# A change to a kernel

A Trainium2 kernel in Tile for eight cores. Each change is traced through the code before it is run; then its result is given, and at the end why.

## The inputs

From the reference program:

~~~python
kernel_name = 'mk_sandwich_d1_jaxref_r4_695eff'
~~~

The reference program's inputs, by name, type and shape, before any split over the cores:

~~~text
L0_attn_x: bfloat16 [16, 1024, 256]
L0_attn_Wq: bfloat16 [128, 128]
L0_attn_Wk: bfloat16 [128, 128]
L0_attn_Wv: bfloat16 [128, 128]
L0_attn_Wo: bfloat16 [256, 128]
L0_attn_bo: bfloat16 [256]
L0_ffn_cn_w1: bfloat16 [256, 256]
L0_ffn_cn_b1: bfloat16 [256]
L0_ffn_cn_w2: bfloat16 [256, 128]
L0_ffn_cn_b2: bfloat16 [128]
L0_ffn_cn_w3: bfloat16 [128, 64]
L0_ffn_cn_b3: bfloat16 [64]
L0_ffn_cn_w4: bfloat16 [64, 1]
L0_ffn_cn_b4: bfloat16 [1]
L0_ffn_gc_w1: bfloat16 [256, 128]
L0_ffn_gc_b1: bfloat16 [128]
L0_ffn_gc_w2: bfloat16 [128, 64]
L0_ffn_gc_b2: bfloat16 [64]
L0_ffn_gc_w3: bfloat16 [64, 1]
L0_ffn_gc_b3: bfloat16 [1]
L0_ffn_adaptive_range: bfloat16 [1]
~~~

## The kernel

This version passes the check below.

~~~python
import concourse.bass as bass
import concourse.tile as tile
from concourse import mybir
BF = mybir.dt.bfloat16
F32 = mybir.dt.float32
I32 = mybir.dt.int32
ACTF = mybir.ActivationFunctionType
ALU = mybir.AluOpType
AX = mybir.AxisListType
EPS = 1e-5
NB = 2
NT = 8
SAFE_SCORE = 72.0
def input_shard_spec() -> dict[str, tuple]:
    return {"L0_attn_x": (("core_a", "core_b", "hbm"), None, None)}
class Slots:
    def __init__(self, n):
        self.ends = [[0.0] for _ in range(n)]
    def when(self):
        return self.ends[0][0]
    def take(self):
        self.ends.pop(0)
        self.ends.append([float("inf")])
        return self.ends[-1]
class Kernel:
    def __init__(self, tc, ins, out):
        self.tc, self.nc, self.ins, self.out = tc, tc.nc, ins, out
        self.slot = None
    def load_inputs(self):
        nc, ins, cst = self.nc, self.ins, self.cst
        src = ins["L0_attn_x"]
        self.x = [cst.tile([128, NT, 256], BF, name=f"x{b}") for b in range(NB)]
        view = [src[b].rearrange("(p j) f -> p j f", j=NT) for b in range(NB)]
        piece = lambda eng, b, h: eng.dma_start(out=self.x[b][:, 4 * h:4 * h + 4, :], in_=view[b][:, 4 * h:4 * h + 4, :])
        self.w_raw = {}
        for n in ("Wk", "Wq", "Wv"):
            self.w_raw[n] = cst.tile([128, 128], BF, name=f"raw_{n}")
        weight = lambda eng, n: eng.dma_start(out=self.w_raw[n][:], in_=ins["L0_attn_" + n][:, :])
        piece(nc.sync, 0, 0)
        weight(nc.scalar, "Wk")
        weight(nc.scalar, "Wq")
        weight(nc.sync, "Wv")
        piece(nc.sync, 0, 1)
        piece(nc.sync, 1, 0)
        piece(nc.sync, 1, 1)
    def load_weights(self):
        nc, ins, cst = self.nc, self.ins, self.cst
        t = cst.tile([128, 2, 128], BF, name="raw_Wo")
        nc.sync.dma_start(out=t[:], in_=ins["L0_attn_Wo"].rearrange("(m p) f -> p m f", p=128))
        self.w_raw["Wo"] = t
        self.bo_raw = cst.tile([1, 256], BF, name="bo_raw")
        nc.sync.dma_start(out=self.bo_raw[:], in_=ins["L0_attn_bo"][:].unsqueeze(0))
        ld = nc.sync
        f = lambda n: ins["L0_ffn_" + n]
        self.w1 = cst.tile([128, 2, 256], BF, name="w1")
        ld.dma_start(out=self.w1[:], in_=f("cn_w1").rearrange("(k p) m -> p k m", p=128))
        self.w2 = cst.tile([128, 2, 128], BF, name="w2")
        ld.dma_start(out=self.w2[:], in_=f("cn_w2").rearrange("(k p) m -> p k m", p=128))
        self.w3 = cst.tile([128, 64], BF, name="w3")
        ld.dma_start(out=self.w3[:], in_=f("cn_w3")[:, :])
        self.g1 = cst.tile([128, 2, 128], BF, name="g1")
        ld.dma_start(out=self.g1[:], in_=f("gc_w1").rearrange("(k p) m -> p k m", p=128))
        self.g2 = cst.tile([128, 64], BF, name="g2")
        ld.dma_start(out=self.g2[:], in_=f("gc_w2")[:, :])
        self.w4c = cst.tile([64, 2], BF, name="w4c")
        ld.dma_start(out=self.w4c[:, 0:1], in_=f("cn_w4")[:, :])
        ld.dma_start(out=self.w4c[:, 1:2], in_=f("gc_w3")[:, :])
        self.bias_bf = cst.tile([128, 8], BF, name="bias_bf")
        nc.gpsimd.memset(self.bias_bf[:], 0.0)
        with nc.allow_non_contiguous_dma("bias columns, a few hundred elements"):
            for k in range(2):
                ld.dma_start(out=self.bias_bf[:, k:k + 1], in_=f("cn_b1")[128 * k:128 * k + 128].unsqueeze(1))
            ld.dma_start(out=self.bias_bf[:, 2:3], in_=f("cn_b2")[:].unsqueeze(1))
            ld.dma_start(out=self.bias_bf[:64, 3:4], in_=f("cn_b3")[:].unsqueeze(1))
            ld.dma_start(out=self.bias_bf[:, 4:5], in_=f("gc_b1")[:].unsqueeze(1))
            ld.dma_start(out=self.bias_bf[:64, 5:6], in_=f("gc_b2")[:].unsqueeze(1))
        self.scal_bf = cst.tile([128, 4], BF, name="scal_bf")
        for i, n in enumerate(("cn_b4", "gc_b3", "adaptive_range")):
            ld.dma_start(out=self.scal_bf[:, i:i + 1], in_=f(n)[:].unsqueeze(0).to_broadcast([128, 1]))
    def constants(self):
        nc, cst = self.nc, self.cst
        for name, dt in (("ident", BF), ("identf", F32)):
            t = cst.tile([128, 128], dt, name=name)
            nc.gpsimd.memset(t[:], 0.0)
            nc.gpsimd.affine_select(out=t[:], in_=t[:], compare_op=ALU.not_equal, fill=1.0, base=0,
                                    pattern=[[-1, 128]], channel_multiplier=1)
            setattr(self, name, t)
        self.half = cst.tile([128, 16], F32, name="half")
        nc.gpsimd.memset(self.half[:], -0.5)
        self.eps = cst.tile([128, 1], F32, name="eps")
        nc.gpsimd.memset(self.eps[:], EPS)
        self.kmask = cst.tile([128, 4], F32, name="kmask")
        nc.vector.tensor_reduce(out=self.kmask[:], in_=self.identf[:].rearrange("p (j m d) -> p m j d", j=4, m=4),
                                axis=AX.XY, op=ALU.add)
    def value_pads(self, b, eng):
        eng.memset(self.vp[b][:], 0.0)
        eng.memset(self.vp[b][:, :, :, 8:9], 1.0)
    def constants2(self):
        nc, cst = self.nc, self.cst
        self.hsel = cst.tile([128, 16], BF, name="hsel")
        with nc.allow_low_precision("zeros and ones"):
            nc.vector.tensor_reduce(out=self.hsel[:], in_=self.identf[:].rearrange("p (h d) -> p h d", d=8),
                                    axis=AX.X, op=ALU.add)
        self.sel = cst.tile([128, 4, 144], BF, name="sel")
        nc.gpsimd.memset(self.sel[:], 0.0)
        rows = self.ident[:].rearrange("p (j r) -> p j r", j=4)
        for m in range(4):
            nc.gpsimd.tensor_copy(self.sel[:, m, 0:128].rearrange("p (j m d) -> p j m d", j=4, m=4)[:, :, m, :],
                                  rows[:, :, 0:8])
            nc.gpsimd.tensor_copy(self.sel[:, m, 128:144].rearrange("p (j m) -> p j m", j=4)[:, :, m:m + 1],
                                  rows[:, :, 8:9])
        self.ones = cst.tile([128, 128], BF, name="ones")
        nc.gpsimd.memset(self.ones[:], 1.0)
        self.row0 = cst.tile([128, 128], BF, name="row0")
        nc.gpsimd.memset(self.row0[:], 0.0)
        nc.gpsimd.memset(self.row0[0:1, :], 1.0)
        self.bo = cst.tile([128, 256], BF, name="bo")
        nc.gpsimd.memset(self.bo[:], 0.0)
        s = cst.tile([1, 2], F32, name="bo_sum")
        nc.vector.tensor_reduce(out=s[:, 0:1], in_=self.bo_raw[:], axis=AX.X, op=ALU.add)
        nc.vector.tensor_scalar(out=s[:, 1:2], in0=s[:, 0:1], scalar1=-1.0 / 256, scalar2=None, op0=ALU.mult)
        nc.vector.tensor_scalar(out=self.bo[0:1, :], in0=self.bo_raw[:], scalar1=s[:, 1:2], scalar2=None, op0=ALU.add)
    def constants3(self):
        nc, cst = self.nc, self.cst
        self.cmat = cst.tile([128, 3, 256], BF, name="cmat")
        nc.gpsimd.memset(self.cmat[:, 0:2, :], -1.0 / 256)
        nc.gpsimd.memset(self.cmat[:, 2, :], 1.0 / 256)
        for k in range(2):
            nc.vector.tensor_scalar(out=self.cmat[:, k, 128 * k:128 * k + 128], in0=self.identf[:], scalar1=-1.0 / 256,
                                    scalar2=None, op0=ALU.add)
        nc.vector.tensor_scalar(out=self.cmat[:, 2, 128:256], in0=self.identf[:], scalar1=-1.0, scalar2=1.0 / 256,
                                op0=ALU.mult, op1=ALU.add)
        self.bias = cst.tile([128, 8], F32, name="bias")
        nc.vector.tensor_copy(self.bias[:], self.bias_bf[:])
        self.scal = cst.tile([128, 4], F32, name="scal")
        nc.vector.tensor_scalar(out=self.scal[:, 0:2], in0=self.scal_bf[:, 0:2], scalar1=0.5, scalar2=None, op0=ALU.mult)
        self.sign = cst.tile([128, 1], F32, name="sign")
        nc.gpsimd.memset(self.sign[0:64, :], 1.0)
        nc.gpsimd.memset(self.sign[64:128, :], -1.0)
        nc.vector.tensor_scalar(out=self.scal[:, 2:3], in0=self.scal_bf[:, 2:3], scalar1=0.7, scalar2=None, op0=ALU.mult)
        nc.vector.tensor_scalar(out=self.scal[:, 3:4], in0=self.scal_bf[:, 2:3], scalar1=0.3, scalar2=self.sign[:],
                                op0=ALU.mult, op1=ALU.mult)
        self.w4 = cst.tile([64, 2, 128], BF, name="w4")
        nc.vector.tensor_copy(self.w4[:], self.w4c[:].unsqueeze(2).to_broadcast([64, 2, 128]))
    def transposed_weights(self, names):
        nc, cst = self.nc, self.cst
        for n in names:
            ps = self.s_tile()
            psb = ps[:, 0:64].bitcast(BF)
            nc.tensor.transpose(psb, self.w_raw[n][:], self.ident[:])
            t = cst.tile([128, 128], BF, name=f"{n}T")
            nc.scalar.copy(t[:], psb)
            setattr(self, n + "T", t)
    def transposed_wo(self):
        nc, cst = self.nc, self.cst
        ps = self.misc_tile()
        psb = ps[:, 0:128].bitcast(BF)
        for m in range(2):
            nc.tensor.transpose(psb[:, 128 * m:128 * m + 128], self.w_raw["Wo"][:, m, :], self.ident[:])
        s = cst.tile([128, 2], F32, name="wo_sum")
        nc.vector.tensor_reduce(out=s[:, 0:1], in_=psb, axis=AX.X, op=ALU.add)
        nc.vector.tensor_scalar(out=s[:, 1:2], in0=s[:, 0:1], scalar1=-1.0 / 256, scalar2=None, op0=ALU.mult)
        self.WoT = cst.tile([128, 256], BF, name="WoT")
        nc.vector.tensor_scalar(out=self.WoT[:], in0=psb, scalar1=s[:, 1:2], scalar2=None, op0=ALU.add)
    def s_tile(self):
        return self.ps.tile([128, 1024], F32, name="S", tag="S", bufs=3)
    def misc_tile(self):
        return self.ps.tile([128, 512], F32, name="misc", tag="misc", bufs=1)
    def rstd(self, out, var):
        nc = self.nc
        n = var.shape[1]
        tmp = self.sm.tile([128, 8], F32, name="ve", tag="ve", bufs=4)
        nc.gpsimd.tensor_scalar(out=tmp[:, 0:n], in0=var, scalar1=1.0, scalar2=EPS, op0=ALU.mult, op1=ALU.add)
        nc.gpsimd.tensor_tensor(out=out, in0=tmp[:, 0:n], in1=self.half[:, 0:n], op=ALU.pow)
    def moments(self, b, half, tiles=range(4), mv=None):
        nc, sm = self.nc, self.sm
        if mv is None:
            mv = sm.tile([128, 4, 2], F32, name="mv", tag="mv", bufs=4)
        for i in tiles:
            st = sm.tile([128, 6], F32, name="st", tag="st", bufs=6)
            nc.vector.bn_stats(out=st[:], in_=self.x[b][:, 4 * half + i, :])
            nc.vector.bn_aggr(out=mv[:, i, :], in_=st[:])
        return mv
    def scales(self, mv, on_act=False):
        nc, sm = self.nc, self.sm
        rs = sm.tile([128, 4], F32, name="rs", tag="rs", bufs=4)
        if on_act:
            ln = sm.tile([128, 4], F32, name="lnv", tag="lnv", bufs=2)
            nc.scalar.activation(out=ln[:], in_=mv[:, :, 1], func=ACTF.Ln, bias=self.eps[:])
            nc.scalar.activation(out=rs[:], in_=ln[:], func=ACTF.Exp, scale=-0.5)
        else:
            self.rstd(rs[:], mv[:, :, 1])
        return rs
    def normed(self, b, half, mv, rs):
        xl = self.wk.tile([128, 4, 128], BF, name="xl", tag="xl", bufs=2)
        for i in range(4):
            self.nc.vector.tensor_scalar(out=xl[:, i, :], in0=self.x[b][:, 4 * half + i, 0:128], scalar1=mv[:, i, 0:1],
                                         scalar2=rs[:, i:i + 1], op0=ALU.subtract, op1=ALU.mult)
        return xl
    def to_features(self, b, half, xl, psum):
        nc = self.nc
        ps = psum()
        psb = ps[:, 0:256].bitcast(BF)
        for i in range(4):
            nc.tensor.transpose(psb[:, 128 * i:128 * i + 128], xl[:, i, :], self.ident[:])
        nc.vector.tensor_copy(self.lT[b][:, 512 * half:512 * half + 512], psb)
    def keys(self, b, half, psum):
        nc = self.nc
        c = slice(512 * half, 512 * half + 512)
        ps = psum()
        nc.tensor.matmul(ps[:, 0:512], lhsT=self.WkT[:], rhs=self.lT[b][:, c], start=True, stop=True)
        nc.vector.tensor_scalar(out=self.kT[b][:, 0, c], in0=ps[:, 0:512], scalar1=self.kmask[:, 0:1], scalar2=None, op0=ALU.mult)
        kt = self.att.tile([128, 512], BF, name="kt", tag="kt", bufs=4)
        nc.vector.tensor_copy(kt[:], ps[:, 0:512])
        return kt
    def key_mask(self, b, half, kt, ms):
        c = slice(512 * half, 512 * half + 512)
        for m in ms:
            self.nc.vector.tensor_scalar(out=self.kT[b][:, m, c], in0=kt[:], scalar1=self.kmask[:, m:m + 1], scalar2=None,
                                         op0=ALU.mult)
    def queries(self, b, half, psum, on_act=False):
        nc = self.nc
        c = slice(512 * half, 512 * half + 512)
        ps = psum()
        nc.tensor.matmul(ps[:, 0:512], lhsT=self.WqT[:], rhs=self.lT[b][:, c], start=True, stop=True)
        if on_act:
            nc.scalar.copy(self.qT[b][:, c], ps[:, 0:512])
        else:
            nc.vector.tensor_copy(self.qT[b][:, c], ps[:, 0:512])
    def value_rows(self, b, half, psum):
        nc = self.nc
        ps = psum()
        for i in range(4):
            t = 4 * half + i
            nc.tensor.matmul(ps[:, 128 * i:128 * i + 128], lhsT=self.lT[b][:, 128 * t:128 * t + 128], rhs=self.WvT[:],
                             start=True, stop=True)
        nc.vector.tensor_copy(self.vp[b][:, 4 * half:4 * half + 4, :, 0:8],
                              ps[:, 0:512].rearrange("p (t h d) -> p t h d", t=4, h=16))
    def norms(self, b, half, kt, psum):
        nc = self.nc
        c = slice(512 * half, 512 * half + 512)
        sqs = []
        for src in (self.qT[b][:, c], kt[:]):
            sq = self.wk.tile([128, 512], BF, name="sq", tag="sq", bufs=4)
            nc.gpsimd.tensor_tensor(out=sq[:], in0=src, in1=src, op=ALU.mult)
            sqs.append(sq)
            yield
        yield
        for dst, sq in enumerate(sqs):
            ps = psum()
            nc.tensor.matmul(ps[0:16, 0:512], lhsT=self.hsel[:], rhs=sq[:], start=True, stop=True)
            nc.vector.tensor_reduce(out=self.nrm[b][:, dst, half:half + 1], in_=ps[0:16, 0:512], axis=AX.X, op=ALU.max)
            yield
    def bound(self, b, psum):
        nc, sm = self.nc, self.sm
        mx = sm.tile([16, 3], F32, name="mx", tag="mx", bufs=2)
        nc.vector.tensor_reduce(out=mx[:, 0:2], in_=self.nrm[b][:], axis=AX.X, op=ALU.max)
        nc.vector.tensor_tensor(out=mx[:, 2:3], in0=mx[:, 0:1], in1=mx[:, 1:2], op=ALU.mult)
        yield
        ps = psum()
        nc.tensor.transpose(ps[0:1, 0:16], mx[:, 2:3], self.identf[0:16, 0:16])
        top = sm.tile([1, 1], F32, name="top", tag="top", bufs=2)
        nc.vector.tensor_reduce(out=top[:], in_=ps[0:1, 0:16], axis=AX.X, op=ALU.max)
        ok = sm.tile([1, 1], F32, name="ok", tag="ok", bufs=2)
        nc.vector.tensor_scalar(out=ok[:], in0=top[:], scalar1=(4.0 * SAFE_SCORE) ** 2, scalar2=None, op0=ALU.is_le)
        if b == 0:
            self.ok0 = ok
        else:
            nc.vector.tensor_tensor(out=self.flag[:], in0=ok[:], in1=self.ok0[:], op=ALU.mult)
    def attention_steps(self, b, qh):
        return [(b, qh, m, kt) for m in range(4) for kt in range(NT)]
    def scores(self, step):
        nc = self.nc
        b, qh, m, kt = step
        es = []
        for pair in range(2):
            s = self.s_tile()
            for i in range(2):
                j = 2 * pair + i
                r = slice(32 * j, 32 * j + 32)
                nc.tensor.matmul(s[:, 512 * i:512 * i + 512], lhsT=self.kT[b][r, m, 128 * kt:128 * kt + 128],
                                 rhs=self.qT[b][r, 512 * qh:512 * qh + 512], start=True, stop=True)
            e = self.wk.tile([128, 1024], BF, name="E", tag="E", bufs=10)
            nc.scalar.activation(out=e[:], in_=s[:], func=ACTF.Exp, scale=0.25)
            es.append(e)
        return es
    def values(self, step, es):
        nc = self.nc
        b, qh, m, kt = step
        if kt == 0:
            self.acc = self.ps.tile([128, 512], F32, name="acc", tag="acc", bufs=1)
        for j in range(4):
            nc.tensor.matmul(self.acc[32 * j:32 * j + 32, :], lhsT=self.vp[b][:, kt, 4 * j + m, :],
                             rhs=es[j // 2][:, 512 * (j % 2):512 * (j % 2) + 512], start=kt == 0, stop=kt == NT - 1)
        if kt == NT - 1:
            nc.vector.tensor_copy(self.A[b][:, m, 512 * qh:512 * qh + 512], self.acc[:])
            self.stored.add((b, qh, m))
    def post(self, b, qh, psum):
        def until(gen, n):
            for _ in range(n):
                next(gen, None)
        last = None
        for i in range(4):
            gen = self.post_tile(b, 4 * qh + i, psum)
            until(gen, 2)
            yield
            if last is not None:
                until(last, 1)
                yield
            until(gen, 1)
            yield
            until(gen, 3)
            yield
            last = gen
        yield
        until(last, 1)
        yield
    def post_tile(self, b, t, psum):
        nc, sm, wk, note = self.nc, self.sm, self.wk, self.note
        mvy = sm.tile([128, 2], F32, name="mvy", tag="mvy", bufs=4)
        ry = sm.tile([128, 1], F32, name="ry", tag="ry", bufs=4)
        mvx = sm.tile([128, 2], F32, name="mvx", tag="mvx", bufs=4)
        rx = sm.tile([128, 1], F32, name="rx", tag="rx", bufs=4)
        c = slice(128 * t, 128 * t + 128)
        yield "PE"
        ps = psum()
        for m in range(4):
            nc.tensor.matmul(ps[:, 0:144], lhsT=self.A[b][:, m, c], rhs=self.sel[:, m, :], start=m == 0, stop=m == 3)
        rc = sm.tile([128, 16], F32, name="rc", tag="rc", bufs=4)
        nc.vector.reciprocal(rc[:], ps[:, 128:144])
        at = wk.tile([128, 16, 8], BF, name="at", tag="at", bufs=4)
        nc.vector.tensor_tensor(out=at[:], in0=ps[:, 0:128].rearrange("p (h d) -> p h d", d=8),
                                in1=rc[:].unsqueeze(2).to_broadcast([128, 16, 8]), op=ALU.mult)
        note("PE", 0.5, "DVE", 0.45)
        yield "PE"
        ps = psum()
        psb = ps[:, 0:64].bitcast(BF)
        nc.tensor.transpose(psb, at[:].rearrange("p h d -> p (h d)"), self.ident[:])
        aT = wk.tile([128, 128], BF, name="aT", tag="aT", bufs=4)
        nc.vector.tensor_copy(aT[:], psb)
        note("PE", 0.11, "DVE", 0.13)
        yield "PE"
        ps = psum()
        nc.tensor.matmul(ps[:, 0:256], lhsT=aT[:], rhs=self.WoT[:], start=True, stop=False)
        nc.tensor.matmul(ps[:, 0:256], lhsT=self.row0[:], rhs=self.bo[:], start=False, stop=True)
        st = sm.tile([128, 6], F32, name="st", tag="st", bufs=6)
        nc.vector.bn_stats(out=st[:], in_=ps[:, 0:256])
        nc.vector.bn_aggr(out=mvy[:], in_=st[:])
        self.rstd(ry[:], mvy[:, 1:2])
        note("PE", 0.4, "DVE", 0.52, "Pool", 0.75, held=True)
        slot = self.slot
        yield "DVE"
        nc.vector.scalar_tensor_tensor(out=self.x2[b][:, t, :], in0=ps[:, 0:256], scalar=ry[:],
                                       in1=self.x[b][:, t, :], op0=ALU.mult, op1=ALU.add)
        st = sm.tile([128, 6], F32, name="st", tag="st", bufs=6)
        nc.vector.bn_stats(out=st[:], in_=self.x2[b][:, t, :])
        nc.vector.bn_aggr(out=mvx[:], in_=st[:])
        self.rstd(rx[:], mvx[:, 1:2])
        note("DVE", 1.0, "Pool", 0.75, release=slot)
        yield "DVE"
        nc.vector.tensor_scalar(out=self.ln2[b][:, t, :], in0=self.x2[b][:, t, :], scalar1=mvx[:, 0:1],
                                scalar2=rx[:], op0=ALU.subtract, op1=ALU.mult)
        note("DVE", 0.28)
        yield "PE"
        ps = psum()
        psb = ps[:, 0:128].bitcast(BF).rearrange("p (k t) -> p k t", k=2)
        for k in range(2):
            nc.tensor.transpose(psb[:, k, :], self.ln2[b][:, t, 128 * k:128 * k + 128], self.ident[:])
        i = t % 4
        nc.vector.tensor_copy(self.f0[b][t // 4][:, :, 128 * i:128 * i + 128], psb)
        note("PE", 0.22, "DVE", 0.2)
    def note(self, *chain, release=None, held=False):
        self.chain = [chain[i:i + 2] for i in range(0, len(chain), 2)]
        self.release, self.held = release, held
    def f_tile(self):
        self.slot = self.slots["F"].take()
        return self.ps.tile([128, 512], F32, name="F", tag="F", bufs=4)
    def p_tile(self):
        self.slot = self.slots["P"].take()
        return self.ps.tile([128, 512], F32, name="P", tag="P", bufs=4)
    def global_net(self, b):
        nc, sm, note = self.nc, self.sm, self.note
        yield "PE"
        ps = self.p_tile()
        for k in range(2):
            for t in range(NT):
                nc.tensor.matmul(ps[:, k:k + 1], lhsT=self.ln2[b][:, t, 128 * k:128 * k + 128],
                                 rhs=self.ones[:, 0:1], start=t == 0, stop=t == NT - 1)
        g = sm.tile([128, 2], BF, name="g", tag="g", bufs=2)
        nc.vector.tensor_scalar(out=g[:], in0=ps[:, 0:2], scalar1=1.0 / 1024, scalar2=None, op0=ALU.mult)
        note("PE", 1.0, "DVE", 0.07)
        yield "PE"
        ps = self.p_tile()
        for k in range(2):
            nc.tensor.matmul(ps[:, 0:1], lhsT=self.g1[:, k, :], rhs=g[:, k:k + 1], start=k == 0, stop=k == 1)
        a = sm.tile([128, 1], BF, name="ga", tag="ga", bufs=2)
        nc.scalar.activation(out=a[:], in_=ps[:, 0:1], func=ACTF.Gelu, bias=self.bias[:, 4:5])
        note("PE", 0.1, "ACT", 0.15)
        yield "PE"
        ps = self.p_tile()
        nc.tensor.matmul(ps[0:64, 0:1], lhsT=self.g2[:], rhs=a[:], start=True, stop=True)
        a2 = sm.tile([64, 1], BF, name="ga2", tag="ga2", bufs=2)
        nc.scalar.activation(out=a2[:], in_=ps[0:64, 0:1], func=ACTF.Gelu, bias=self.bias[0:64, 5:6])
        note("PE", 0.1, "ACT", 0.15)
        yield "PE"
        ps = self.p_tile()
        nc.tensor.matmul(ps[:, 0:1], lhsT=self.w4[:, 1, :], rhs=a2[:], start=True, stop=True)
        tg = sm.tile([128, 1], F32, name="tg", tag="tg", bufs=2)
        nc.scalar.activation(out=tg[:], in_=ps[:, 0:1], func=ACTF.Tanh, bias=self.scal[:, 1:2], scale=0.5)
        al = sm.tile([128, 2], F32, name="al", tag="al", bufs=2)
        nc.vector.tensor_scalar(out=al[:, 0:1], in0=tg[:], scalar1=self.scal[:, 2:3], scalar2=0.1, op0=ALU.mult, op1=ALU.add)
        nc.vector.tensor_scalar(out=al[:, 1:2], in0=al[:, 0:1], scalar1=self.sign[:], scalar2=None, op0=ALU.mult)
        self.alpha[b] = al
        note("PE", 0.1, "ACT", 0.15, "DVE", 0.3)
    def couple(self, b, h):
        nc, wk, sm, note = self.nc, self.wk, self.sm, self.note
        f = self.f0[b][h]
        for c in range(3):
            h1 = wk.tile([128, 2, 512], BF, name="h1", tag="h1", bufs=4)
            for m in range(2):
                yield "PE", "F"
                ps = self.f_tile()
                for k in range(2):
                    nc.tensor.matmul(ps[:], lhsT=self.w1[:, k, 128 * m:128 * m + 128], rhs=f[:, k, :], start=k == 0, stop=k == 1)
                nc.scalar.activation(out=h1[:, m, :], in_=ps[:], func=ACTF.Gelu, bias=self.bias[:, m:m + 1])
                note("PE", 0.6, "ACT", 0.57)
            yield "PE", "F"
            ps = self.f_tile()
            for k in range(2):
                nc.tensor.matmul(ps[:], lhsT=self.w2[:, k, :], rhs=h1[:, k, :], start=k == 0, stop=k == 1)
            h2 = wk.tile([128, 512], BF, name="h2", tag="h2", bufs=4)
            nc.scalar.activation(out=h2[:], in_=ps[:], func=ACTF.Gelu, bias=self.bias[:, 2:3])
            note("PE", 0.6, "ACT", 0.57)
            yield "PE", "F"
            ps = self.f_tile()
            nc.tensor.matmul(ps[0:64, :], lhsT=self.w3[:], rhs=h2[:], start=True, stop=True)
            h3 = wk.tile([64, 512], BF, name="h3", tag="h3", bufs=4)
            nc.scalar.activation(out=h3[:], in_=ps[0:64, :], func=ACTF.Gelu, bias=self.bias[0:64, 3:4])
            note("PE", 0.3, "ACT", 0.57)
            yield "PE", "F"
            ps = self.f_tile()
            nc.tensor.matmul(ps[:], lhsT=self.w4[:, 0, :], rhs=h3[:], start=True, stop=True)
            tt = wk.tile([128, 512], BF, name="tt", tag="tt", bufs=4)
            nc.scalar.activation(out=tt[:], in_=ps[:], func=ACTF.Tanh, bias=self.scal[:, 0:1], scale=0.5)
            note("PE", 0.3, "ACT", 0.57)
            if c == 0:
                yield "after", f"alpha{b}"
            yield "DVE"
            cs = wk.tile([128, 512], BF, name="cs", tag="cs", bufs=4)
            nc.vector.tensor_scalar(out=cs[:], in0=tt[:], scalar1=self.scal[:, 3:4], scalar2=self.alpha[b][:, 1:2],
                                    op0=ALU.mult, op1=ALU.add)
            p = wk.tile([128, 2, 512], BF, name="p", tag="p", bufs=5)
            for k in range(2):
                nc.vector.tensor_tensor(out=p[:, k, :], in0=cs[:], in1=f[:, 1 - k, :], op=ALU.mult)
            note("DVE", 1.0)
            if c < 2:
                yield "DVE"
                fn = wk.tile([128, 2, 512], BF, name="fn", tag="fn", bufs=9)
                nc.vector.tensor_tensor(out=fn[:, 0, :], in0=f[:, 0, :], in1=p[:, 0, :], op=ALU.add)
                nc.vector.tensor_tensor(out=fn[:, 1, :], in0=f[:, 1, :], in1=p[:, 1, :], op=ALU.subtract)
                note("DVE", 0.68)
                f = fn
        self.last[b, h] = f, p
    def final(self, b, h, i):
        nc, sm, note = self.nc, self.sm, self.note
        yield "after", f"couple{b}{h}"
        f, p = self.last[b, h]
        t = 4 * h + i
        cols = slice(128 * i, 128 * i + 128)
        yield "PE", "P"
        ps = self.p_tile()[:, 0:256]
        for n, (lhs, block) in enumerate(((f[:, 0, cols], 0), (f[:, 1, cols], 1), (p[:, 0, cols], 0), (p[:, 1, cols], 2))):
            nc.tensor.matmul(ps, lhsT=lhs, rhs=self.cmat[:, block, :], start=n == 0, stop=n == 3)
        note("PE", 0.7, held=True)
        slot = self.slot
        yield "DVE"
        st = sm.tile([128, 6], F32, name="st", tag="st", bufs=6)
        nc.vector.bn_stats(out=st[:], in_=ps)
        mv = sm.tile([128, 2], F32, name="mvf", tag="mvf", bufs=6)
        nc.vector.bn_aggr(out=mv[:], in_=st[:])
        rf = sm.tile([128, 1], F32, name="rf", tag="rf", bufs=6)
        self.rstd(rf[:], mv[:, 1:2])
        note("DVE", 0.52, "Pool", 0.75)
        yield "DVE"
        nc.vector.scalar_tensor_tensor(out=self.mine[b][h][:, i, :], in0=ps, scalar=rf[:], in1=self.x2[b][:, t, :],
                                       op0=ALU.mult, op1=ALU.add)
        note("DVE", 0.42, release=slot)
    def ship(self, b, h):
        for i in range(4):
            yield "after", f"final{b}{h}{i}"
        yield "Pool"
        self.send(self.cc, b, h)
        self.note("Pool", 0.3)
    def send(self, cc, b, h):
        nc = self.nc
        ev, mine = self.every[b][h], self.mine[b][h]
        sem = cc.sems[2 * b + h]
        inc = cc.remote_dma_broadcast_einops(ev[:], mine[:].rearrange("p i f -> p (i f)"), remote_sem=sem,
                                             repeat="R p f -> S R p f" if b == 0 else "R p f -> S p R f")
        cc.wait_inc(sem, 16, acquire=[ev[:]])
        src = ev[:].rearrange("r p f -> p r f") if b == 0 else ev[:]
        view = self.out.rearrange("(r b) (p j) f -> b p r j f", b=NB, j=NT)[b]
        for r0 in range(0, 8, 4):
            eng = nc.sync
            eng.dma_start(out=view[:, r0:r0 + 4, 4 * h:4 * h + 4, :],
                          in_=src[:, r0:r0 + 4, :].rearrange("p r (j f) -> p r j f", f=256))
    def redo(self, b):
        tc, nc = self.tc, self.nc
        sm = self.sm
        pick = self.att.tile([16, 16, 128], BF, name=f"pick{b}", tag="pick", bufs=1)
        nc.vector.tensor_copy(pick[:], self.ident[0:16, 0:16].unsqueeze(2).to_broadcast([16, 16, 128]))
        shift = self.att.tile([16, 1024], BF, name=f"shift{b}", tag="shift", bufs=1)
        mxs = self.att.tile([128, NT, 16], F32, name=f"mxs{b}", tag="mxs", bufs=1)
        km = self.att.tile([128, 1024], BF, name=f"km{b}", tag="km", bufs=1)
        vm = self.att.tile([128, NT, 4, 32], BF, name=f"vm{b}", tag="vm", bufs=1)
        pm = self.att.tile([16, 4, 128], BF, name=f"pm{b}", tag="pm", bufs=1)
        def head_keys(m):
            nc.vector.tensor_copy(km[:], self.kT[b][:, bass.ds(m, 1), :].rearrange("p o k -> p (o k)"))
        with tc.For_i(0, 4) as m:
            head_keys(m)
            for t in range(NT):
                for j in range(4):
                    r = slice(32 * j, 32 * j + 32)
                    s = self.s_tile()
                    for half in range(2):
                        c = slice(512 * half, 512 * half + 512)
                        nc.tensor.matmul(s[:, c], lhsT=self.qT[b][r, 128 * t:128 * t + 128], rhs=km[r, c], start=True, stop=True)
                    nc.vector.tensor_reduce(out=mxs[:, t, bass.ds(m + 4 * j, 1)], in_=s[:], axis=AX.X, op=ALU.max)
        nc.vector.tensor_scalar(out=mxs[:], in0=mxs[:], scalar1=-1.0, scalar2=None, op0=ALU.mult)
        for t in range(NT):
            ps = self.misc_tile()
            nc.tensor.transpose(ps[0:16, 0:128], mxs[:, t, :], self.identf[:])
            nc.vector.tensor_copy(shift[:, 128 * t:128 * t + 128], ps[0:16, 0:128])
        with tc.For_i(0, 4) as m:
            head_keys(m)
            for j in range(4):
                h = bass.ds(m + 4 * j, 1)
                nc.vector.tensor_copy(vm[:, :, j:j + 1, :], self.vp[b][:, :, h, :])
                nc.vector.tensor_copy(pm[:, j:j + 1, :], pick[:, h, :])
            for qh in range(2):
                c = slice(512 * qh, 512 * qh + 512)
                acc = self.ps.tile([128, 512], F32, name="acc", tag="acc", bufs=1)
                for kt in range(NT):
                    es = []
                    for pair in range(2):
                        s = self.s_tile()
                        for i in range(2):
                            j = 2 * pair + i
                            r = slice(32 * j, 32 * j + 32)
                            d = s[:, 512 * i:512 * i + 512]
                            nc.tensor.matmul(d, lhsT=km[r, 128 * kt:128 * kt + 128], rhs=self.qT[b][r, c], start=True, stop=False)
                            nc.tensor.matmul(d, lhsT=pm[:, j, :], rhs=shift[:, c], start=False, stop=True)
                        e = self.wk.tile([128, 1024], BF, name="E", tag="E", bufs=10)
                        nc.scalar.activation(out=e[:], in_=s[:], func=ACTF.Exp, scale=0.25)
                        es.append(e)
                    for j in range(4):
                        nc.tensor.matmul(acc[32 * j:32 * j + 32, :], lhsT=vm[:, kt, j, :],
                                         rhs=es[j // 2][:, 512 * (j % 2):512 * (j % 2) + 512], start=kt == 0, stop=kt == NT - 1)
                nc.vector.tensor_copy(self.A[b][:, bass.ds(m, 1), c].rearrange("p o k -> p (o k)"), acc[:])
        for qh in range(2):
            if (b, qh) != (1, 1):
                for _ in self.post(b, qh, self.misc_tile):
                    pass
    def run(self):
        tc, nc = self.tc, self.nc
        with tc.sbuf_pool(name="cst", bufs=1) as cst, tc.sbuf_pool(name="sm", bufs=2) as sm:
            self.cst, self.sm = cst, sm
            t2 = lambda shape, name, dt=BF: [cst.tile(shape, dt, name=f"{name}{b}") for b in range(NB)]
            self.A = t2([128, 4, 1024], "A")
            self.x2 = t2([128, NT, 256], "x2")
            self.ln2 = t2([128, NT, 256], "ln2")
            self.f0 = [[cst.tile([128, 2, 512], BF, name=f"f{b}_{h}") for h in range(2)] for b in range(NB)]
            self.alpha = [None] * NB
            self.nrm = t2([16, 2, 2], "nrm", F32)
            self.flag = cst.tile([1, 1], I32, name="flag")
            self.mine = [[cst.tile([128, 4, 256], BF, name=f"mine{b}_{h}") for h in range(2)] for b in range(NB)]
            self.every = [[nc.dram_tensor(f"every0_{h}", [8, 128, 1024], BF) for h in range(2)],
                          [cst.tile([128, 8, 1024], BF, name=f"every1_{h}") for h in range(2)]]
            shared = [e[:] for row in self.every for e in row]
            with tc.collective(replica_groups=[list(range(8))], shared_outs=shared, sems=4) as cc:
                self.body(cc)
    def body(self, cc):
        tc, nc = self.tc, self.nc
        self.cc = cc
        with tc.psum_pool(name="ps", bufs=1) as ps, tc.sbuf_pool(name="att", bufs=1) as att, \
                tc.sbuf_pool(name="wk", bufs=2) as wk:
            self.ps, self.cst2, self.att, self.wk = ps, att, att, wk
            t2 = lambda shape, name, dt=BF: [att.tile(shape, dt, name=f"{name}{b}") for b in range(NB)]
            self.lT = t2([128, 1024], "lT")
            self.qT = t2([128, 1024], "qT")
            self.kT = t2([128, 4, 1024], "kT")
            self.vp = t2([128, NT, 16, 32], "vp")
            E = mybir.EngineType
            with tc.manual_schedule(engines={E.Activation, E.PE, E.DVE}):
                self.attention_phase()
        with tc.psum_pool(name="ps2", bufs=1) as ps, tc.sbuf_pool(name="wk2", bufs=2) as wk:
            self.ps, self.wk = ps, wk
            with tc.manual_schedule(engines={E.Activation, E.PE, E.DVE, E.Pool}):
                self.ffn_phase()
    def attention_phase(self):
        nc = self.nc
        nc.scalar.preload_act_table_set("natural_log_exp_and_others")
        self.load_inputs()
        self.constants()
        self.value_pads(0, nc.vector)
        self.transposed_weights(("Wk", "Wq", "Wv"))
        kts = {}
        mv0 = self.moments(0, 0)
        rs0 = self.scales(mv0, on_act=True)
        mv1 = self.moments(0, 1, (0, 1))
        xl = self.normed(0, 0, mv0, rs0)
        self.moments(0, 1, (2,), mv1)
        self.to_features(0, 0, xl, self.s_tile)
        self.moments(0, 1, (3,), mv1)
        rs1 = self.scales(mv1)
        kts[0, 0] = self.keys(0, 0, self.s_tile)
        self.queries(0, 0, self.s_tile, on_act=True)
        self.value_rows(0, 0, self.misc_tile)
        def rest_of_b0():
            psum = self.misc_tile
            xl = self.normed(0, 1, mv1, rs1)
            yield
            self.to_features(0, 1, xl, psum)
            yield
            kts[0, 1] = self.keys(0, 1, psum)
            yield
            self.value_rows(0, 1, psum)
            yield
            for h in range(2):
                self.key_mask(0, h, kts[0, h], (1,))
            yield
            self.queries(0, 1, psum)
            yield
            for h in range(2):
                self.key_mask(0, h, kts[0, h], (2, 3))
            self.load_weights()
            self.constants2()
            yield
            for h in range(2):
                yield from self.norms(0, h, kts[0, h], psum)
            yield from self.bound(0, psum)
            yield
            self.transposed_wo()
            yield
        def all_of_b1():
            psum = self.misc_tile
            self.value_pads(1, nc.gpsimd)
            for h in range(2):
                mv = self.moments(1, h)
                rs = self.scales(mv)
                yield
                xl = self.normed(1, h, mv, rs)
                yield
                yield
                self.to_features(1, h, xl, psum)
                yield
                kts[1, h] = self.keys(1, h, psum)
                yield
                self.queries(1, h, psum)
                self.key_mask(1, h, kts[1, h], (1, 2, 3))
                yield
                yield
                self.value_rows(1, h, psum)
                yield
        def checks_of_b1():
            for h in range(2):
                yield from self.norms(1, h, kts[1, h], self.misc_tile)
            yield from self.bound(1, self.misc_tile)
            yield
            self.constants3()
            yield
        lag = 2
        pending = []
        work = []
        def values_behind(n):
            while pending and len(pending) > n + (pending[0][0][3] == 0):
                self.values(*pending.pop(0))
        def attend(b, qh):
            for step in self.attention_steps(b, qh):
                pending.append((step, self.scores(step)))
                values_behind(lag)
                while work:
                    try:
                        next(work[0])
                        break
                    except StopIteration:
                        work.pop(0)
        def finish_work():
            while work:
                for _ in work.pop(0):
                    pass
        def post_of(b, qh):
            while (b, qh, 3) not in self.stored:
                yield
            yield
            yield from self.post(b, qh, self.misc_tile)
        self.stored = set()
        b1 = all_of_b1()
        work += [rest_of_b0(), b1, post_of(0, 0), checks_of_b1(), post_of(0, 1), post_of(1, 0)]
        attend(0, 0)
        attend(0, 1)
        while b1 in work:
            behind = work.pop(0)
            for _ in behind:
                pass
        attend(1, 0)
        attend(1, 1)
        values_behind(-1)
        finish_work()
        nc.scalar.preload_act_table_set("gelu_and_others")
        self.guard()
    def ffn_phase(self):
        self.last = {}
        self.slots = {"F": Slots(4), "P": Slots(4)}
        todo = []
        add = lambda name, gen, *deps: todo.append((name, self.after(deps, gen)))
        posts = [f"post{t}" for t in range(4, 8)]
        for t in range(4, 8):
            add(f"post{t}", self.tagged(self.post_tile(1, t, self.p_tile)))
        add("alpha0", self.tagged(self.global_net(0)))
        add("alpha1", self.tagged(self.global_net(1)), *posts)
        for b in range(NB):
            for h in range(2):
                for i in range(4):
                    add(f"final{b}{h}{i}", self.final(b, h, i))
                add(f"ship{b}{h}", self.ship(b, h))
        add("couple00", self.couple(0, 0))
        add("couple01", self.couple(0, 1))
        add("couple11", self.couple(1, 1), *posts)
        add("couple10", self.couple(1, 0))
        self.list_schedule(todo)
    def after(self, deps, gen):
        for d in deps:
            yield "after", d
        yield from gen
    def tagged(self, gen):
        for engine in gen:
            yield (engine[:2], "P") if engine.startswith("PE") else engine
    def list_schedule(self, todo):
        hop, near = 0.25, 0.15
        free = dict.fromkeys(("PE", "ACT", "DVE", "Pool"), 0.0)
        done = {}
        names = [name for name, _ in todo]
        gens = [gen for _, gen in todo]
        ready = [0.0] * len(gens)
        want = [None] * len(gens)
        live = []
        def advance(i):
            try:
                want[i] = next(gens[i])
                if isinstance(want[i], str):
                    want[i] = want[i], None
                return True
            except StopIteration:
                done[names[i]] = ready[i]
                return False
        def settle(i):
            while want[i][0] == "after" and want[i][1] in done:
                ready[i] = max(ready[i], done[want[i][1]])
                if not advance(i):
                    return False
            return True
        live = [i for i in range(len(gens)) if advance(i)]
        while live:
            moved = True
            while moved:
                before = len(done)
                live = [i for i in live if settle(i)]
                moved = len(done) > before
            if not live:
                break
            starts = {}
            for i in live:
                engine, tag = want[i]
                if engine != "after":
                    starts[i] = max(ready[i], free[engine], self.slots[tag].when() if tag else 0.0)
            first = min(starts.values())
            i = min(i for i, s in starts.items() if s <= first + near)
            t = starts[i]
            self.slot = None
            alive = advance(i)
            engine = None
            for e, cost in self.chain:
                t = max(t + (hop if engine else 0.0), free[e]) + cost
                free[e] = t
                engine = e
            if self.slot is not None and not self.held:
                self.slot[0] = t
            if self.release is not None:
                self.release[0] = t
            ready[i] = t + hop
            if not alive:
                done[names[i]] = ready[i]
                live.remove(i)
    def delayed(self, n, g):
        for _ in range(n):
            yield
        yield from g
    def guard(self):
        tc, nc = self.tc, self.nc
        safe = nc.values_load(self.flag[:], min_val=0, max_val=1)
        with tc.If(safe == 0):
            for b in range(NB):
                self.redo(b)
            nc.scalar.preload_act_table_set("gelu_and_others")
def kernel(tc: tile.TileContext, ins: dict, outs: list) -> None:
    Kernel(tc, ins, outs[0]).run()
~~~

## The check

Each version is built for the chip and then run in the instruction-level simulator with its race detector on. The run must end, and the outputs must be finite and agree with the reference within bounds. A version can fail by a data race, a semaphore race, a deadlock, NaN or inf, wrong values, a read of memory that it has not written, or a refusal by the build. The simulator fills memory that was never written with NaN and refuses most reads of bytes that still belong to an earlier tile. Tile gives a tile its slot at its first write; tiles of one tag take their slots in the order in which the code first writes them, while other ready work may be reordered; a deadlock over slots is found when the kernel is built.

## Change 1, to the kernel above

~~~diff
--- before.py
+++ after.py
@@ -1,6 +1,8 @@
 import concourse.bass as bass
 import concourse.tile as tile
 from concourse import mybir
+from concourse.libnrt import (TRN2_NUM_CORES_PER_NODE, PhysicalAddress, get_dma_mask_from_physical,
+                             logical_to_physical_core_id)
 BF = mybir.dt.bfloat16
 F32 = mybir.dt.float32
 I32 = mybir.dt.int32
@@ -492,26 +494,32 @@
         self.send(self.cc, b, h)
         self.note("Pool", 0.3)
     def send(self, cc, b, h):
-        nc = self.nc
-        ev, mine = self.every[b][h], self.mine[b][h]
-        sem = cc.sems[2 * b + h]
-        inc = cc.remote_dma_broadcast_einops(ev[:], mine[:].rearrange("p i f -> p (i f)"), remote_sem=sem,
-                                             repeat="R p f -> S R p f" if b == 0 else "R p f -> S p R f")
-        cc.wait_inc(sem, 16, acquire=[ev[:]])
-        src = ev[:].rearrange("r p f -> p r f") if b == 0 else ev[:]
-        view = self.out.rearrange("(r b) (p j) f -> b p r j f", b=NB, j=NT)[b]
-        for r0 in range(0, 8, 4):
-            eng = nc.sync
-            eng.dma_start(out=view[:, r0:r0 + 4, 4 * h:4 * h + 4, :],
-                          in_=src[:, r0:r0 + 4, :].rearrange("p r (j f) -> p r j f", f=256))
+        tc, nc = self.tc, self.nc
+        ev, mine, sem = self.every[b][h], self.mine[b][h], cc.sems[2 * b + h]
+        to_rank0 = lambda arm: PhysicalAddress.from_phys(logical_to_physical_core_id(arm.logical - arm.logical % 8))
+        for arm in tc.SwitchCoreId([mybir.EngineType.Pool], n=TRN2_NUM_CORES_PER_NODE):
+            rank = arm.logical % 8
+            if rank == 0:
+                if (b, h) == (0, 0):
+                    cc.wait_entry_barrier(synchronizes=[ev[:]])
+                masks = [get_dma_mask_from_physical(logical_to_physical_core_id(arm.logical + r), arm.pa.phys)
+                         for r in range(1, 8)]
+                cc.wait_inc(sem, sum(m.bit_count() for m in masks), acquire=[ev[:]])
+            else:
+                to = to_rank0(arm)
+                cc.remote_dma(ev[:, rank - 1, :], mine[:].rearrange("p i f -> p (i f)"), remote_sem=sem, pid=to.pnc,
+                              routing_id=to.rid, dma_engine_mask=get_dma_mask_from_physical(arm.pa.phys, to.phys))
+        view = self.out.rearrange("(r b) (p j) f -> b p r j f", b=NB, j=NT)[b][:, :, 4 * h:4 * h + 4, :]
+        with tc.If(self.pid == 0):
+            nc.sync.dma_start(out=view[:, 0, :, :], in_=mine[:])
+            for r0, r1 in ((1, 4), (4, 8)):
+                nc.sync.dma_start(out=view[:, r0:r1, :, :],
+                                  in_=ev[:, r0 - 1:r1 - 1, :].rearrange("p r (j f) -> p r j f", f=256))
     def redo(self, b):
         tc, nc = self.tc, self.nc
         sm = self.sm
-        pick = self.att.tile([16, 16, 128], BF, name=f"pick{b}", tag="pick", bufs=1)
-        nc.vector.tensor_copy(pick[:], self.ident[0:16, 0:16].unsqueeze(2).to_broadcast([16, 16, 128]))
-        shift = self.att.tile([16, 1024], BF, name=f"shift{b}", tag="shift", bufs=1)
+        km, shift = self.lT[0], self.lT[1][0:16, :]
         mxs = self.att.tile([128, NT, 16], F32, name=f"mxs{b}", tag="mxs", bufs=1)
-        km = self.att.tile([128, 1024], BF, name=f"km{b}", tag="km", bufs=1)
         vm = self.att.tile([128, NT, 4, 32], BF, name=f"vm{b}", tag="vm", bufs=1)
         pm = self.att.tile([16, 4, 128], BF, name=f"pm{b}", tag="pm", bufs=1)
         def head_keys(m):
@@ -536,7 +544,7 @@
             for j in range(4):
                 h = bass.ds(m + 4 * j, 1)
                 nc.vector.tensor_copy(vm[:, :, j:j + 1, :], self.vp[b][:, :, h, :])
-                nc.vector.tensor_copy(pm[:, j:j + 1, :], pick[:, h, :])
+                nc.vector.tensor_copy(pm[:, j, :], self.ident[0:16, h].to_broadcast([16, 128]))
             for qh in range(2):
                 c = slice(512 * qh, 512 * qh + 512)
                 acc = self.ps.tile([128, 512], F32, name="acc", tag="acc", bufs=1)
@@ -574,8 +582,7 @@
             self.nrm = t2([16, 2, 2], "nrm", F32)
             self.flag = cst.tile([1, 1], I32, name="flag")
             self.mine = [[cst.tile([128, 4, 256], BF, name=f"mine{b}_{h}") for h in range(2)] for b in range(NB)]
-            self.every = [[nc.dram_tensor(f"every0_{h}", [8, 128, 1024], BF) for h in range(2)],
-                          [cst.tile([128, 8, 1024], BF, name=f"every1_{h}") for h in range(2)]]
+            self.every = [[cst.tile([128, 7, 1024], BF, name=f"every{b}_{h}") for h in range(2)] for b in range(NB)]
             shared = [e[:] for row in self.every for e in row]
             with tc.collective(replica_groups=[list(range(8))], shared_outs=shared, sems=4) as cc:
                 self.body(cc)
@@ -601,6 +608,7 @@
         nc = self.nc
         nc.scalar.preload_act_table_set("natural_log_exp_and_others")
         self.load_inputs()
+        self.pid = nc.sync.partition_id()
         self.constants()
         self.value_pads(0, nc.vector)
         self.transposed_weights(("Wk", "Wq", "Wv"))
~~~

### Trace

1. Hunks in order.
- Imports: `TRN2_NUM_CORES_PER_NODE`, `PhysicalAddress`, `get_dma_mask_from_physical`, `logical_to_physical_core_id`.
- `send`: the broadcast becomes a gather into rank 0. It touches `every[b][h]`, `mine[b][h]`, `cc.sems[2*b+h]`, a Pool switch over cores, and an `If` on `self.pid` around three output DMAs.
- `redo`: `km` and `shift` become `lT[0]` and `lT[1][0:16, :]`; `pick` goes.
- `redo`, second loop: `pm[:, j, :]` now comes from `ident[0:16, h]`.
- `run`: all four `every` tiles are SBUF `[128, 7, 1024]`; two were DRAM and two were SBUF `[128, 8, 1024]`.
- `attention_phase`: `self.pid = nc.sync.partition_id()`.

2. Space in the attention phase, bytes per partition, small tiles rounded to 32.
- `cst`: the inputs, weights and constants come to 18976. `A` adds 16384, `x2`, `ln2` and `f0` add 24576, `nrm` and `flag` 96, `mine` 8192, and `every` 4 × 14336 = 57344. Total 125568.
- `sm`: 64 small slots of 32 and `rc` 4 × 64 = 2304. Running total 127872.
- `att`: `lT` 4096, `qT` 4096, `kT` 16384, `vp` 16384, `kt` 4096, `mxs` 512, `vm` 2048, `pm` 1024 = 48640. Running total 176512.
- `wk`: `xl` 2048, `sq` 4096, `E` 20480, `at` 1024, `aT` 1024 = 28672. Total 205184.

The Trainium skill's SBUF page gives about 208 KiB usable, so about 7,600 bytes remain. The feed-forward phase swaps `att` and `wk` for about 55296 and is smaller. The space holds.

3. Can `lT[0]` be overwritten as `km` while something still needs it? `lT` is read by `keys`, `queries` and `value_rows` only. `redo` reads `kT`, `qT` and `vp`, and its `post` reads `A`, `x` and weights. All `lT` readers are traced before `guard()`, so the new writes follow them as tracked write-after-read dependencies. For b = 1, `km` and `shift` are rewritten after the b = 0 loops that read them. `shift` has 16 partitions from partition 0, and `transpose(ps[0:16, 0:128])` still feeds it. Every column of both is written before its matmul reads it. No live data is lost.

4. `pm`: `h = bass.ds(m + 4*j, 1)` makes `self.ident[0:16, h]` a `[16, 1]` view, broadcast to `[16, 128]`. Formerly `pick[p, h, :]` was `ident[p, h]` repeated 128 times, so the value is the same. At m = 0, j = 0 the column is 0; at m = 2, j = 1 it is 6; at m = 3, j = 3 it is 15, inside the tile. Both sides are BF in SBUF on VectorE. This agrees.

5. Gather addresses. Rank 1 writes `ev[:, 0, :]`, rank 4 writes `ev[:, 3, :]`, rank 7 writes `ev[:, 6, :]`, each `[128, 1024]` from `mine` seen as `[128, 1024]`. Rank 0 reads `ev[:, 0:3, :]` into output ranks 1 to 3 and `ev[:, 3:7, :]` into 4 to 7, with `mine` for rank 0. `view` after `[b]` is p, r, j, f, cut to j in `4*h:4*h+4`; `mine[:]` is `[128, 4, 256]`. Shapes match, and all eight rows of r are covered for each b and h. Seven slots suffice because rank 0 sends nothing.

6. Semaphore count. Rank 0 waits for `sum(m.bit_count() for m in masks)` with masks from (core of r, rank 0). The sender uses `get_dma_mask_from_physical(arm.pa.phys, to.phys)`, with `to` the core `arm.logical - arm.logical % 8`. The argument order is the same at both ends, so the masks agree. The skill's DMA page says each participating engine posts an increment; whether the remote helper adds exactly one per mask bit lies in unseen lines. The wait needs the sum of all seven senders, so no subset of them meets it early. Each (b, h) has its own semaphore: 0, 1, 2, 3, each used once. No second round can fill an earlier wait.

7. Could a sender write before rank 0 has entered? The only explicit barrier wait is rank 0's, under `(b, h) == (0, 0)`. The old broadcast call had none beside it either, so any waiting on the sending side is inside the `cc` helpers, which are not printed. Rank 0's own explicit call is consistent with the sending helper doing it for senders, since rank 0 has no send. Is (0, 0) first? `couple00` has the lowest index of the couples and its finals come first in `todo`, so `ship00` is expected first. In any case no local instruction writes `every`, so a late barrier on rank 0 leaves no local write to conflict. This remains open only in the helper.

8. Can the output DMAs read `ev` before it lands? `cc.wait_inc(..., acquire=[ev[:]])` runs on Pool in rank 0's arm. The `If` is traced after the switch and its DMAs name `ev`, so Tile orders them after the acquire. `mine` is written by DVE in `final`, and `ship` yields until `final{b}{h}0` to `3` are scheduled; it is never rewritten. The remote read and the local read of `mine` are both reads.

9. Does the `If` have its condition? `self.pid` is made on `nc.sync`, and only `nc.sync` instructions are inside. It is created before `guard`'s conditional, on the straight path, so every path defines it. SP is not in either `manual_schedule` engine set. Neither branch holds an instruction that another core waits for. On ranks 1 to 7 the block is skipped, and no printed wait depends on it. No cycle appears.

10. Output on ranks 1 to 7: nothing is written there any more. If those copies were compared, NaN would appear. Nothing printed says which rank's output is read; rank 0's is complete, by step 5. This is the largest doubt besides step 7.

11. Weighing: no printed line shows a certain fault. Space, shapes, mask counts and reuse of `lT` close. The riskiest new access is the remote write to `ev[:, rank - 1, :]` with rank 0's read of it, closed by `cc.wait_inc(sem, sum(...), acquire=[ev[:]])`. Residual risks are unwritten outputs on the other ranks (NaN), then the barrier on the sending side (a race). The forecast is a pass.

Verdict before the run: it passes the check (chance of passing: 66 in 100).

### Result

The version passed the check.

## Why change 1 passed

A near version read memory that it had not written, or went out of bounds:

~~~text
concourse.bass_interp.WorkerFailure: Worker process crashed during simulation: 7 (exit code 1), 8 (exit code 1)
Worker 7 raised RuntimeError: Attempt to read data for sbuf tensor every0_0_117 (id: 23) accessed memory that's uninitialized
(The other workers' errors are in this exception's `raised`, and on stderr.)
~~~

From that version to this one:

~~~diff
--- before.py
+++ after.py
@@ -511,8 +511,9 @@
                               routing_id=to.rid, dma_engine_mask=get_dma_mask_from_physical(arm.pa.phys, to.phys))
         view = self.out.rearrange("(r b) (p j) f -> b p r j f", b=NB, j=NT)[b][:, :, 4 * h:4 * h + 4, :]
-        nc.sync.dma_start(out=view[:, 0, :, :], in_=mine[:])
-        for r0, r1 in ((1, 4), (4, 8)):
-            nc.sync.dma_start(out=view[:, r0:r1, :, :],
-                              in_=ev[:, r0 - 1:r1 - 1, :].rearrange("p r (j f) -> p r j f", f=256))
+        with tc.If(self.pid == 0):
+            nc.sync.dma_start(out=view[:, 0, :, :], in_=mine[:])
+            for r0, r1 in ((1, 4), (4, 8)):
+                nc.sync.dma_start(out=view[:, r0:r1, :, :],
+                                  in_=ev[:, r0 - 1:r1 - 1, :].rearrange("p r (j f) -> p r j f", f=256))
     def redo(self, b):
         tc, nc = self.tc, self.nc
@@ -608,4 +609,5 @@
         nc.scalar.preload_act_table_set("natural_log_exp_and_others")
         self.load_inputs()
+        self.pid = nc.sync.partition_id()
         self.constants()
         self.value_pads(0, nc.vector)
~~~

The weakest place is the read of `ev` for the output. Only ranks 1 to 7 execute `cc.remote_dma(ev[:, rank - 1, :], ...)`, and all of them aim at rank 0, so on every other rank `every[b][h]` is never written.

`with tc.If(self.pid == 0):` keeps those ranks from reading it. The near version ran the same three output DMAs on every core, and worker 7 stopped on `every0_0_117` as uninitialized. That tensor is `every[0][0]`, and the only printed reads of it are the two `in_=ev[:, r0 - 1:r1 - 1, :]` DMAs that `send` issues for `b` = 0, `h` = 0. `self.pid = nc.sync.partition_id()` supplies the condition on the queue that issues them.

On rank 0, `cc.wait_inc(sem, ..., acquire=[ev[:]])` only declares the count, and the later reads of `ev` wait for it. The seven mask counts are summed from the same (sender, rank 0) pairs that the senders use, so, if the helper adds one per mask bit, a smaller set of arrivals cannot meet it. Slots 0 to 6 hold ranks 1 to 7, and `mine` fills row 0 of `view`.

The deciding rule, that a `dma_start` may not read SBUF memory never written, comes from the check and the message. The passing kernel before the change had no such hazard, since its broadcast filled `every` on every core.

On a chip. No chip run of this version is shown, and a pass in the simulator leaves that open.

The trace in hindsight. Steps 5, 6 and 8 carried the forecast, for rank 0. Step 9 treated the `If` only as a question of condition and cycles, and no step said that it keeps ranks 1 to 7 from reading an `ev` nobody wrote.

Step 8 is false: "runs on Pool in rank 0's arm". By default `cc.wait_inc` executes nothing and makes later accesses to `ev` wait.

The space sums of step 2 recount to 205184 with about 7,600 left, as written. Steps 6 and 7 rested on helper lines not printed (increments per mask bit, the sending side's barrier); the pass shows neither failed here. Step 10's doubt is settled: unwritten outputs on ranks 1 to 7 did not fail the check.

To carry over. When a broadcast becomes a gather to one core, list for each core which receive buffers anyone fills, and check that every read of them is guarded to the receiving core, besides checking the semaphore total there.
